# A change to a kernel

A Trainium2 kernel in Tile. Each change is traced through the code before it is run; then its result is given, and at the end why.

## The inputs

From the reference program:

~~~python
kernel_name = 'mk_conv_attn_hybrid_d2_conv_nhwc96_61e016'
~~~

The reference program's inputs, by name, type and shape:

~~~text
x: float32 [32, 56, 56, 96]
L0_conv_ln_w: float32 [96]
L0_conv_ln_b: float32 [96]
L0_conv_w_in: float32 [96, 384]
L0_conv_b_in: float32 [384]
L0_conv_conv_w: float32 [3, 3, 192, 96]
L0_conv_conv_b: float32 [96]
L1_attn_w1: float32 [192, 96]
L1_attn_bn1_gamma: float32 [192]
L1_attn_bn1_beta: float32 [192]
L1_attn_bn1_mean: float32 [192]
L1_attn_bn1_var: float32 [192]
L1_attn_r: float32 [192, 192]
L1_attn_i: float32 [192, 192]
L1_attn_rb: float32 [192]
L1_attn_ib: float32 [192]
L1_attn_w2: float32 [96, 192]
L1_attn_bn2_gamma: float32 [96]
L1_attn_bn2_beta: float32 [96]
L1_attn_bn2_mean: float32 [96]
L1_attn_bn2_var: float32 [96]
L1_ffn_W1: float32 [384, 96]
L1_ffn_b1: float32 [384]
L1_ffn_W2: float32 [96, 384]
L1_ffn_b2: float32 [96]
~~~

## The kernel

This version passes the check below.

~~~python
from contextlib import ExitStack
import numpy as np
import concourse.bass as bass
import concourse.tile as tile
from concourse import mybir
from concourse.masks import make_identity
from concourse._compat import with_exitstack
F32 = mybir.dt.float32
F16 = mybir.dt.float16
F8 = mybir.dt.float8e5
AF = mybir.ActivationFunctionType
ALU = mybir.AluOpType
AX = mybir.AxisListType
C = 96
HW = 56
N = HW * HW
N1, N2 = 112, 28
S = 56
NP = S // 2
PG = 4
NS = NP // PG
H = 192
FF = 384
WG, WC = HW // 4, 6
PAIRS = ((1, 3), (2, 4), (0, 5))
G4 = 4
NG = N2 // G4
EPS = 1e-5
LN_CHUNKS = ((0, 8), (8, 16), (16, 24), (24, 28))
LN_W, LN_B, CONV_B, B_IN, BN1, BN2, RD, RB, NPAR = 0, 1, 2, 3, 5, 13, 17, 21, 25
def width(p):
    return 2 * N2 + (p < PG)
def first(p):
    return 2 * (2 * N2 * p + min(p, PG))
@with_exitstack
def hybrid_kernel(ctx: ExitStack, tc: tile.TileContext, x, par, w_in, conv_w, w1, w2, fw1, fb1, fw2, fb2, fa, fb, ib, ia, rows6, out):
    nc = tc.nc
    nb = x.shape[0]
    const = ctx.enter_context(tc.tile_pool(name="const", bufs=1))
    ident = const.tile([128, 128], F32, name="ident")
    make_identity(nc, ident)
    mhalf = const.tile([N1, N2], F32, name="mhalf")
    nc.gpsimd.memset(mhalf, -0.5)
    fa_sb = const.tile([N1, 112], F32, name="fa_sb")
    ia_sb = const.tile([113, N1], F32, name="ia_sb")
    fb_sb = const.tile([112, first(NP)], F32, name="fb_sb")
    ib_sb = const.tile([114, NP, 112], F32, name="ib_sb")
    par_sb = const.tile([C, NPAR], F32, name="par_sb")
    convb = par_sb[:, CONV_B : CONV_B + 1]
    wv = const.tile([C + 1, WC, 3, C], F32, name="wv")
    rows6_sb = const.tile([N1, 2 * WC * WG], F32, name="rows6_sb")
    w1a = const.tile([C + 1, H], F32, name="w1a")
    w2a = const.tile([C, 2, C], F32, name="w2a")
    w1q = const.tile([C, FF], F8, name="w1q")
    w2q = const.tile([128, 3, C], F8, name="w2q")
    b1q = const.tile([128, 3], F32, name="b1q")
    b2q = const.tile([N1, G4, C], F16, name="b2q")
    xas = [const.tile([N1, 8, C + 1], F32, name=f"xa{i}") for i in range(2)]
    img = const.tile([C + 1, 2, N2 + 2, WC, WG], F32, name="img")
    ys = [const.tile([113, G4, C], F32, name=f"y{i}") for i in range(4)]
    scal = const.tile([C, 3, 2], F32, name="scal")
    xnp = ctx.enter_context(tc.tile_pool(name="xnp", bufs=2))
    sums = ctx.enter_context(tc.tile_pool(name="sums", bufs=8))
    stp = ctx.enter_context(tc.tile_pool(name="stp", bufs=3))
    psum = ctx.enter_context(tc.tile_pool(name="psum", bufs=1, space=bass.MemoryType.PSUM))
    psq = ctx.enter_context(tc.tile_pool(name="psq", bufs=2, space=bass.MemoryType.PSUM))
    def stats(t, kind, b, i):
        n = t.shape[1]
        name = f"{kind}_{b}_{i}"
        st = stp.tile([N1, n, 3], F32, tag=f"st{kind}", name=f"st_{name}")
        for j in range(0, n, 2):
            nc.vector.bn_stats(
                st[:, j : j + 2].rearrange("p j s -> p (j s)"), t[:, j : j + 2, :C].rearrange("p j c -> p c j")
            )
        var = stp.tile([N1, n], F32, tag="var", name=f"var_{name}")
        nc.vector.tensor_scalar(var, st[:, :, 2], 1.0 / C, EPS, ALU.mult, ALU.add)
        rs = sums.tile([N1, n], F32, tag=f"rs{kind}", name=f"rs_{name}")
        nc.gpsimd.tensor_tensor(rs, var, mhalf[:, :n], ALU.pow)
        return st[:, :, 1], var, rs
    def norm(t, mu_rs, b, i):
        n = t.shape[1]
        xc = xnp.tile([N1, n, C], F32, tag="xnc", name=f"xn_c_{b}_{i}")
        mu, _, rs = (v.unsqueeze(2).to_broadcast([N1, n, C]) for v in mu_rs)
        nc.gpsimd.tensor_tensor(xc, t[:, :, :C], mu, ALU.subtract)
        nc.gpsimd.tensor_tensor(xc, xc, rs, ALU.mult)
        return [xc[:, j : j + G4, :] for j in range(0, n, G4)]
    def to_channels(xs, b, g, kind):
        rows = xs.shape[2]
        ps = psum.tile([rows, G4, N1], F32, tag="tp", name=f"tp_{kind}_{b}_{g}")
        for j in range(G4):
            nc.tensor.transpose(ps[:, j, :], xs[:, j, :], ident[:N1, :N1])
        return ps
    def image(xa, n, b, j0):
        ps = psq.tile([C + 1, n, 2, WC * WG], F32, tag="q", name=f"im_{b}_{j0}")
        for j in range(n):
            nc.tensor.matmul(ps[:, j], xa[:, j, :], rows6_sb, start=True, stop=True)
        nc.scalar.copy(img[:, :, j0 + 1 : j0 + 1 + n].rearrange("c h j k g -> c j h (k g)"), ps)
    def conv(s, part, b, i):
        j0, j1 = LN_CHUNKS[i]
        n = j1 - j0
        ps = s[part] = psq.tile([C, 2, 2, n, WG], F32, tag="q", name=f"cv_{b}_{i}_{part}")
        for at, k in enumerate(PAIRS[part]):
            for dx in range(3):
                cols = img[:, :, j0 + dx : j1 + dx, k, :]
                nc.tensor.matmul(ps[:, at], wv[:, k, dx, :], cols, start=(dx == 0), stop=(dx == 2))
        if part == 0:
            m = s["m"] = work.tile([C, 2, 2, n, WG], F32, tag="m", name=f"m_{b}_{i}")
            nc.scalar.copy(m, s.pop(0))
    def conv_sums(s, b, i):
        j0, j1 = LN_CHUNKS[i]
        n = j1 - j0
        m, ps = s.pop("m"), s.pop(1)
        sd = s["sd"] = work.tile([C, 2, 2, 2, n, WG], F32, tag="sd", name=f"sd_{b}_{i}")
        nc.vector.tensor_tensor(sd[:, 0], m, ps, ALU.add)
        nc.vector.tensor_tensor(sd[:, 1], m, ps, ALU.subtract)
        s["y"] = work.tile([C, n, WG, 4, 2], F32, tag="s", name=f"s_{b}_{i}")
        conv_row(s, 1, 1, 2.0)
        conv_row(s, 2, 0, 4.0)
    def conv_row(s, r, at, scale):
        row = s["y"][:, :, :, r, :].rearrange("c j g h -> c h j g")
        nc.vector.scalar_tensor_tensor(row, s["sd"][:, at, 1], scale, s["sd"][:, at, 0], ALU.mult, ALU.add)
    def conv_silu(s):
        sd = s["sd"]
        nc.vector.tensor_tensor(sd[:, :, 0], s.pop(2), sd[:, :, 0], ALU.add)
        conv_row(s, 0, 0, 1.0)
        conv_row(s, 3, 1, 8.0)
        nc.scalar.activation(s["y"], s["y"], AF.Silu, bias=convb)
    def to_tokens(s, b, g):
        pt = psq.tile([N1, G4, C], F32, tag="q", name=f"st_{b}_{g}")
        for j in range(G4):
            nc.tensor.transpose(pt[:, j, :], s[:, j].rearrange("c r i h -> c (r i h)"), ident[:C, :C])
        return pt
    def channels(xs, b, g):
        ps = to_channels(xs, b, g, "n2")
        n2t = w3.tile([C + 1, G4, N1], F32, tag="n2t", name=f"n2t_{b}_{g}")
        nc.scalar.copy(n2t, ps)
        return n2t
    def product_a(n2t, rs, b, g, j2):
        ph = psum2.tile([N1, 2, H], F32, tag="c", name=f"ph_{b}_{g}_{j2}")
        for j in range(2):
            nc.tensor.matmul(ph[:, j, :], n2t[:, 2 * j2 + j, :], w1a, start=True, stop=True)
        h = work.tile([N1, 2, H], F32, tag="h", name=f"h_{b}_{g}_{j2}")
        for j in range(2):
            nc.scalar.activation(h[:, j], ph[:, j], AF.Relu, scale=rs[:, 2 * j2 + j : 2 * j2 + j + 1])
        return h
    def transform_a(h, u, b, g, j2):
        pa = psum2.tile([112, 2, H], F32, tag="b", name=f"pa_{b}_{g}_{j2}")
        nc.tensor.matmul(pa, fa_sb, h, start=True, stop=True)
        nc.scalar.copy(u[:, 2 * j2 : 2 * j2 + 2, :], pa)
    def forward(at, b, g, i):
        w = width(g * PG)
        px = psum2.tile([C, PG, 2, w], F32, tag="c", name=f"px_{b}_{g}_{i}")
        for j in range(PG):
            p = g * PG + j
            nc.tensor.matmul(px[:, j], at[:, j, i * C : (i + 1) * C], fb_sb[:, first(p) : first(p + 1)], start=True, stop=True)
        idg, ibi = par_sb[:, RD + 2 + i : RD + 3 + i], par_sb[:, RB + 2 + i : RB + 3 + i]
        re, im = px[:, :, 0, :], px[:, :, 1, :]
        av = work.tile([C, 3, PG, w], F32, tag="av", name=f"av_{b}_{g}_{i}")
        nc.scalar.activation(av[:, 0], im, AF.Abs, scale=idg)
        nc.scalar.activation(av[:, 2], re, AF.Identity, scale=idg, bias=ibi)
        nc.scalar.activation(av[:, 1], re, AF.Relu, scale=scal[:, 0, i : i + 1], bias=scal[:, 1, i : i + 1])
        return px, av
    def parts(px, av, b, g, i):
        w = width(g * PG)
        rd, mrd = par_sb[:, RD + i : RD + i + 1], scal[:, 2, i : i + 1]
        re, im = px[:, :, 0, :], px[:, :, 1, :]
        sv = work.tile([C, 3, PG, w], F32, tag="sv", name=f"sv_{b}_{g}_{i}")
        nc.vector.scalar_tensor_tensor(sv[:, 0], re, rd, av[:, 0], ALU.mult, ALU.add)
        nc.vector.scalar_tensor_tensor(sv[:, 1], im, mrd, av[:, 2], ALU.mult, ALU.add)
        nc.scalar.activation(sv[:, 1], sv[:, 1], AF.Relu)
        nc.vector.scalar_tensor_tensor(sv[:, 2], im, rd, av[:, 2], ALU.mult, ALU.add)
        return sv
    def relus(sv, av, gt, i):
        rb = par_sb[:, RB + i : RB + i + 1]
        nc.vector.scalar_tensor_tensor(gt[:, i, :, 0, :], sv[:, 0], rb, av[:, 1], ALU.add, ALU.max)
        nc.vector.scalar_tensor_tensor(gt[:, i, :, 1, :], sv[:, 2], 0.0, sv[:, 1], ALU.max, ALU.subtract)
    def product_w2(gt, b, g):
        k = 2 * width(g * PG)
        pg = psum2.tile([k, PG, C], F32, tag="b", name=f"pg_{b}_{g}")
        for j in range(PG):
            for i in range(2):
                lhs = gt[:, i, j].rearrange("c r k -> c (r k)")
                nc.tensor.matmul(pg[:, j, :], lhs, w2a[:, i, :], start=(i == 0), stop=(i == 1))
        gw = work.tile([k, PG, C], F32, tag="gw", name=f"gw_{b}_{g}")
        nc.scalar.copy(gw, pg)
        return gw
    def inverse(gw, b, g):
        pe = psum2.tile([112, PG, C], F32, tag="b", name=f"pe_{b}_{g}")
        for j in range(PG):
            nc.tensor.matmul(pe[:, j, :], ib_sb[: gw.shape[0], g * PG + j, :], gw[:, j, :], start=True, stop=True)
        es = work.tile([112, PG, C], F32, tag="es", name=f"es_{b}_{g}")
        nc.scalar.copy(es, pe)
        return es
    def transform_out(y, b, g):
        py = psum2.tile([N1, G4, C], F32, tag="c", name=f"py_{b}_{g}")
        nc.tensor.matmul(py, ia_sb, y, start=True, stop=True)
        return py
    def ffn_tokens(xs, b, g):
        ps = to_channels(xs, b, g, "n3")
        n3t = work.tile([C, G4 * N1], F8, tag="n3t", name=f"n3t_{b}_{g}")
        nc.vector.tensor_copy(n3t, ps.rearrange("c j p -> c (j p)"), saturate=False)
        return n3t
    def ffn_in(n3t, b, g, k):
        pf = psum.tile([128, G4 * N1], F32, tag="a", name=f"pf_{b}_{g}_{k}")
        nc.tensor.matmul(pf, w1q[:, k * 128 : (k + 1) * 128], n3t, start=True, stop=True)
        h1 = w3.tile([128, G4 * N1], F16, tag="h1", name=f"h1_{b}_{g}_{k}")
        nc.scalar.copy(h1, pf)
        return h1
    def ffn_relu(h1, hq, b, g, k):
        h2 = w3.tile([128, G4 * N1], F16, tag="h2", name=f"h2_{b}_{g}_{k}")
        nc.vector.tensor_scalar(h2, h1, b1q[:, k : k + 1], 0.0, ALU.add, ALU.max)
        nc.vector.tensor_copy(hq[:, k, :], h2, saturate=False)
    def ffn_out(hq, b, g):
        po = psum2.tile([N1, G4, C], F32, tag="b", name=f"po_{b}_{g}")
        for j in range(G4):
            for k in range(3):
                nc.tensor.matmul(
                    po[:, j, :], hq[:, k, j * N1 : (j + 1) * N1], w2q[:, k, :], start=(k == 0), stop=(k == 2)
                )
        y1 = work.tile([N1, G4, C], F16, tag="y1", name=f"y1_{b}_{g}")
        nc.scalar.copy(y1, po)
        return y1
    def ffn_add(y1, tg, o, b, g):
        y2 = work.tile([N1, G4, C], F16, tag="y2", name=f"y2_{b}_{g}")
        nc.vector.tensor_tensor(y2, y1, b2q, ALU.add)
        nc.gpsimd.tensor_tensor(o, tg, y2, ALU.add)
    class Image:
        def __init__(self, b):
            self.b = b
            self.tokens = x[b].rearrange("(p j) c -> p j c", j=N2)
            self.result = out[b].rearrange("(p j) c -> p j c", j=N2)
            self.x, self.t, self.s, self.n2t, self.hq = {}, {}, {}, {}, {}
            self.u, self.at, self.gt, self.gw, self.held = {}, {}, {}, {}, {}
            self.xa, self.xc, self.rs, self.xl, self.y = {}, [], {}, {}, {}
        def load(self, i):
            j0, j1 = LN_CHUNKS[i]
            self.t[i] = tpool.tile([N1, j1 - j0, C + 1], F32, tag=f"t{i}", name=f"t_{self.b}_{i}")
            self.x[i] = xpool.tile([N1, j1 - j0, C], F32, tag="x", name=f"x_{self.b}_{i}")
            nc.sync.dma_start(self.x[i], self.tokens[:, j0:j1, :])
        def group(self, g, tiles=None):
            return (tiles or self.t)[g // 2][:, g % 2 * G4 : (g % 2 + 1) * G4, :]
    def ended(g):
        return [g // 2] if g % 2 or g == NG - 1 else []
    def fetch(im, i):
        j0, j1 = LN_CHUNKS[i]
        im.xl[i] = xnp.tile([N1, j1 - j0, C], F32, tag="xl", name=f"xl_{im.b}_{i}")
        nc.sync.dma_start(im.xl[i], im.tokens[:, j0:j1, :])
    def take_in(im, i):
        if i + 1 < len(LN_CHUNKS):
            fetch(im, i + 1)
        xl = im.xl.pop(i)
        n = xl.shape[1]
        _, _, rs = stats(xl, "a", im.b, i)
        im.xa[i] = xas[(im.b * len(LN_CHUNKS) + i) % len(xas)]
        nc.gpsimd.tensor_tensor(im.xa[i][:, :n, :C], xl, rs.unsqueeze(2).to_broadcast([N1, n, C]), ALU.mult)
    def make_image(im, i, j, n):
        image(im.xa[i][:, j : j + n], n, im.b, LN_CHUNKS[i][0] + j)
    def make_seam(im):
        nc.scalar.copy(img[:, 1, 0], img[:, 0, N2])
        nc.scalar.copy(img[:, 0, N2 + 1], img[:, 1, 1])
    def conv_part(im, i, part):
        if part == 0:
            im.load(i)
            im.s[i] = {}
        conv(im.s[i], part, im.b, i)
    def conv_first(im, i):
        conv_sums(im.s[i], im.b, i)
    def conv_last(im, i):
        conv_silu(im.s[i])
    def conv_tokens(im, g):
        im.held["st", g] = to_tokens(im.s[g // 2]["y"][:, g % 2 * G4 :], im.b, g)
    def conv_end(im, g):
        nc.vector.tensor_tensor(im.group(g)[:, :, :C], im.held.pop(("st", g)), im.group(g, im.x), ALU.add)
        for i in ended(g):
            im.rs[i] = stats(im.t[i], "b", im.b, i)
    def deviation(im, i):
        _, var, rs = im.rs[i]
        nc.vector.tensor_tensor(im.t[i][:, :, C], var, rs, ALU.mult)
    def tokens_a(im, g):
        im.n2t[g] = channels(im.group(g), im.b, g)
    def forth(im, g, j2):
        rs = im.rs[g // 2][2][:, g % 2 * G4 : (g % 2 + 1) * G4]
        im.held["h", g, j2] = product_a(im.n2t[g], rs, im.b, g, j2)
    def forth_a(im, g, j2):
        if g + j2 == 0:
            im.da = dram.tile([N2, 112, H], F32, tag="da", name=f"da_{im.b}")
        if j2 == 0:
            im.u[g] = w3.tile([112, G4, H], F32, tag="u", name=f"u_{im.b}_{g}")
        transform_a(im.held.pop(("h", g, j2)), im.u[g], im.b, g, j2)
        if j2 == 1:
            nc.sync.dma_start(im.da[g * G4 : (g + 1) * G4].rearrange("n m c -> m n c"), im.u.pop(g))
    def fetch_a(im, g):
        if g < NS:
            im.at[g] = w3.tile([112, PG, H], F32, tag="at", name=f"at_{im.b}_{g}")
            rows = im.da.rearrange("n (k p) c -> (n k) p c", p=NP)
            nc.sync.dma_start(im.at[g], rows[:, g * PG : (g + 1) * PG, :])
    def second(im, g, i):
        im.held["px", g, i] = forward(im.at[g], im.b, g, i)
        if i == 1:
            im.at.pop(g)
            fetch_a(im, g + 3)
    def second_parts(im, g, i):
        px, av = im.held.pop(("px", g, i))
        im.held["sv", g, i] = parts(px, av, im.b, g, i), av
    def second_relus(im, g, i):
        if i == 0:
            im.gt[g] = work.tile([C, 2, PG, 2, width(g * PG)], F32, tag="gt", name=f"gt_{im.b}_{g}")
        relus(*im.held.pop(("sv", g, i)), im.gt[g], i)
    def second_w2(im, g):
        im.gw[g] = product_w2(im.gt.pop(g), im.b, g)
    def second_back(im, g):
        if g == 0:
            im.de = dram.tile([NP, 112, C], F32, tag="de", name=f"de_{im.b}")
        es = inverse(im.gw.pop(g), im.b, g)
        nc.sync.dma_start(im.de[g * PG : (g + 1) * PG].rearrange("p m c -> m p c"), es)
    def fetch_y(im, g):
        if g < NG:
            im.y[g] = ys[(im.b * NG + g) % len(ys)]
            rows = im.de.rearrange("p (k n) c -> (p k) n c", n=N2)
            nc.sync.dma_start(im.y[g][:112], rows[:, g * G4 : (g + 1) * G4, :])
    def back(im, g):
        im.held["py", g] = transform_out(im.y.pop(g), im.b, g)
        fetch_y(im, g + 3)
    def back_end(im, g):
        tg = im.group(g)[:, :, :C]
        nc.vector.tensor_tensor(tg, im.held.pop(("py", g)), tg, ALU.add)
        for i in ended(g):
            im.xc += norm(im.t[i], stats(im.t[i], "c", im.b, i), im.b, i)
    def ffn_start(im, g):
        im.held["n3", g] = ffn_tokens(im.xc[g], im.b, g)
    def ffn_first(im, g, k):
        im.held["h1", g, k] = ffn_in(im.held["n3", g], im.b, g, k)
    def ffn_middle(im, g, k):
        if k == 0:
            im.hq[g] = w3.tile([128, 3, G4 * N1], F8, tag="hq", name=f"hq_{im.b}_{g}")
        ffn_relu(im.held.pop(("h1", g, k)), im.hq[g], im.b, g, k)
    def ffn_second(im, g):
        im.held["y1", g] = ffn_out(im.hq.pop(g), im.b, g)
    def ffn_end(im, g):
        o = w3.tile([N1, G4, C], F32, tag="o", name=f"o_{im.b}_{g}")
        ffn_add(im.held.pop(("y1", g)), im.group(g)[:, :, :C], o, im.b, g)
        nc.sync.dma_start(im.result[:, g * G4 : (g + 1) * G4, :], o)
    order = []
    def plan(b):
        im = Image(b)
        def put(when, f, *args):
            order.append((b + when, len(order), lambda: f(im, *args)))
        put(MAKE - 0.3, fetch, 0)
        for i, (j0, j1) in enumerate(LN_CHUNKS):
            at = MAKE + 0.185 * i
            put(at - 0.12, take_in, i)
            for part, j in enumerate(range(0, j1 - j0, 3)):
                put(at + 0.05 * part, make_image, i, j, min(3, j1 - j0 - j))
            at = CONV + 0.185 * i
            for part in range(3):
                put(at + 0.06 * part, conv_part, i, part)
            put(at + 0.075, conv_first, i)
            put(at + 0.135, conv_last, i)
            for part, g in enumerate(range(j0 // G4, j1 // G4)):
                put(at + 0.19 + 0.07 * part, conv_tokens, g)
                put(at + 0.2 + 0.07 * part, conv_end, g)
            put(at + 0.33, deviation, i)
        put(MAKE + 0.62, make_seam)
        for g in range(NG):
            at = FIRST + 0.12 * g
            put(at - 0.06, tokens_a, g)
            for j2 in range(2):
                put(at + 0.03 * j2, forth, g, j2)
                put(at + 0.05 + 0.03 * j2, forth_a, g, j2)
            at = BACK + 0.12 * g
            put(at, back, g)
            put(at + 0.015, back_end, g)
            at = FFN + 0.12 * g
            put(at - 0.05, ffn_start, g)
            for k in range(3):
                put(at + 0.035 * k, ffn_first, g, k)
                put(at + 0.035 * k + 0.015, ffn_middle, g, k)
            put(at + 0.13, ffn_second, g)
            put(at + 0.15, ffn_end, g)
        for g in range(3):
            put(FIRST + 0.81, fetch_a, g)
            put(BACK - 0.06, fetch_y, g)
        for g in range(NS):
            at = 0.125 * g
            for i in range(2):
                put(at + 0.06 * i, second, g, i)
                put(at + 0.06 * i + 0.02, second_parts, g, i)
                put(at + 0.06 * i + 0.035, second_relus, g, i)
            put(at + 0.15, second_w2, g)
            put(at + 0.2, second_back, g)
    MAKE, CONV, FIRST, BACK, FFN = -2.06, -1.38, -0.94, 1.08, 1.4
    for b in range(nb):
        plan(b)
    order.sort(key=lambda step: step[:2])
    def run(until):
        while order and order[0][0] < until:
            order.pop(0)[2]()
    for xa in xas:
        nc.gpsimd.memset(xa[:, :, C : C + 1], 1.0)
    nc.gpsimd.memset(img[:, 0, 0], 0.0)
    nc.gpsimd.memset(img[:, 1, N2 + 1], 0.0)
    nc.scalar.dma_start(rows6_sb, rows6)
    run(CONV - 0.05)
    with tc.tile_pool(name="setup", bufs=1) as sp, tc.tile_pool(
        name="setup_ps", bufs=2, space=bass.MemoryType.PSUM
    ) as spp:
        nc.sync.dma_start(par_sb, par)
        win = sp.tile([C, H], F32, name="win")
        nc.sync.dma_start(win, w_in)
        cw = sp.tile([C, 2, 9, C], F32, name="cw")
        for g in range(2):
            nc.scalar.dma_start(cw[:, g], conv_w.rearrange("k (g d) o -> g d k o", g=2)[g])
        centre = sp.tile([C, C], F32, name="centre")
        nc.vector.tensor_scalar(centre, ident[:C, :C], -1.0 / C, None, ALU.add)
        diag = sp.tile([C, C + 1], F32, name="diag")
        nc.vector.tensor_scalar(diag[:, :C], centre, par_sb[:, LN_W : LN_W + 1], None, ALU.mult)
        nc.vector.tensor_copy(diag[:, C : C + 1], par_sb[:, LN_B : LN_B + 1])
        wt = sp.tile([C, 2, C + 1], F32, name="wt")
        for g in range(2):
            ps = spp.tile([128, 512], F32, tag="ps", name=f"ps_wt{g}")
            nc.tensor.matmul(ps[:C, : C + 1], win[:, g * C : (g + 1) * C], diag, start=True, stop=True)
            nc.vector.tensor_copy(wt[:, g, :], ps[:C, : C + 1])
            nc.vector.tensor_tensor(
                wt[:, g, C : C + 1], wt[:, g, C : C + 1], par_sb[:, B_IN + g : B_IN + g + 1], ALU.add
            )
        weff = sp.tile([C + 1, 9, C], F32, name="weff")
        for k in range(9):
            ps = spp.tile([128, 512], F32, tag="ps", name=f"ps_we{k}")
            for g in range(2):
                nc.tensor.matmul(ps[: C + 1, :C], wt[:, g, :], cw[:, g, k, :], start=(g == 0), stop=(g == 1))
            nc.vector.tensor_copy(weff[:, k, :], ps[: C + 1, :C])
        r0, r1, r2 = (weff[:, 3 * y : 3 * y + 3, :] for y in range(3))
        even = sp.tile([C + 1, 3, C], F32, name="even")
        nc.vector.tensor_scalar(wv[:, 0], r0, 0.25, None, ALU.mult)
        nc.vector.tensor_copy(wv[:, 5], r2)
        for k, s0, s1 in ((1, -1.0 / 6, -1.0 / 6), (3, 1.0 / 24, 1.0 / 12)):
            nc.vector.tensor_scalar(even, r0, s0, None, ALU.mult)
            nc.vector.scalar_tensor_tensor(even, r2, s0 if k == 1 else 4 * s0, even, ALU.mult, ALU.add)
            nc.vector.scalar_tensor_tensor(wv[:, k], r1, s1, even, ALU.mult, ALU.add)
            nc.vector.scalar_tensor_tensor(wv[:, k + 1], r1, -s1, even, ALU.mult, ALU.add)
        def bn_fold(scale, bias, at, n):
            p = par_sb[:, at : at + 4 * n]
            nc.vector.tensor_scalar(scale, p[:, 3 * n : 4 * n], EPS, None, ALU.add)
            nc.gpsimd.tensor_tensor(scale, scale, mhalf[:C, :n], ALU.pow)
            nc.vector.tensor_tensor(scale, scale, p[:, 0:n], ALU.mult)
            nc.vector.tensor_tensor(bias, p[:, 2 * n : 3 * n], scale, ALU.mult)
            nc.vector.tensor_tensor(bias, p[:, n : 2 * n], bias, ALU.subtract)
        s1 = sp.tile([C, 2], F32, name="s1")
        o1 = sp.tile([C, 2], F32, name="o1")
        bn_fold(s1, o1, BN1, 2)
        w1s = sp.tile([C, 2, C + 1], F32, name="w1s")
        nc.sync.dma_start(w1s[:, :, :C], w1.rearrange("(g h) c -> h g c", g=2))
        for g in range(2):
            nc.vector.tensor_scalar(w1s[:, g, :C], w1s[:, g, :C], s1[:, g : g + 1], None, ALU.mult)
            nc.vector.tensor_copy(w1s[:, g, C : C + 1], o1[:, g : g + 1])
            ps = spp.tile([128, 512], F32, tag="ps", name=f"ps_w1{g}")
            nc.tensor.transpose(ps[: C + 1, :C], w1s[:, g, :], ident[:C, :C])
            nc.vector.tensor_copy(w1a[:, g * C : (g + 1) * C], ps[: C + 1, :C])
        ps = spp.tile([128, 512], F32, tag="ps", name="ps_w1c")
        nc.tensor.matmul(ps[:C, :H], centre, w1a[:C], start=True, stop=True)
        nc.vector.tensor_copy(w1a[:C], ps[:C, :H])
        s2 = sp.tile([C, 1], F32, name="s2")
        o2 = sp.tile([C, 1], F32, name="o2")
        bn_fold(s2, o2, BN2, 1)
        w2s = sp.tile([C, H], F32, name="w2s")
        nc.sync.dma_start(w2s, w2)
        nc.vector.tensor_scalar(w2s, w2s, s2, None, ALU.mult)
        for g in range(2):
            ps = spp.tile([128, 512], F32, tag="ps", name=f"ps_w2{g}")
            nc.tensor.transpose(ps[:C, :C], w2s[:, g * C : (g + 1) * C], ident[:C, :C])
            nc.vector.tensor_copy(w2a[:, g, :], ps[:C, :C])
        ps = spp.tile([128, 512], F32, tag="ps", name="ps_o2")
        nc.tensor.transpose(ps[:1, :C], o2, ident[:C, :C])
        row = sp.tile([1, G4, C], F32, name="row")
        for i in range(G4):
            nc.vector.tensor_copy(row[:, i, :], ps[:1, :C])
        for y in ys:
            nc.sync.dma_start(y[112:113], row)
        nc.vector.tensor_scalar(scal[:, 0, :], par_sb[:, RD : RD + 2], 2.0, None, ALU.mult)
        nc.vector.tensor_scalar(scal[:, 1, :], par_sb[:, RB : RB + 2], 2.0, None, ALU.mult)
        nc.vector.tensor_scalar(scal[:, 2, :], par_sb[:, RD : RD + 2], -1.0, None, ALU.mult)
        f1 = sp.tile([128, 3, C], F32, name="f1")
        nc.sync.dma_start(f1, fw1.rearrange("(k h) c -> h k c", k=3))
        f2 = sp.tile([C, FF], F32, name="f2")
        nc.sync.dma_start(f2, fw2)
        for k in range(3):
            ps = spp.tile([128, 512], F32, tag="ps", name=f"ps_f1{k}")
            nc.tensor.transpose(ps[:C, :128], f1[:, k, :], ident)
            nc.vector.tensor_copy(w1q[:, k * 128 : (k + 1) * 128], ps[:C, :128], saturate=False)
            ps = spp.tile([128, 512], F32, tag="ps", name=f"ps_f2{k}")
            nc.tensor.transpose(ps[:128, :C], f2[:, k * 128 : (k + 1) * 128], ident[:C, :C])
            nc.vector.tensor_copy(w2q[:, k, :], ps[:128, :C], saturate=False)
        b1 = sp.tile([128, 3], F32, name="b1")
        nc.sync.dma_start(b1, fb1)
        b18 = sp.tile([128, 3], F8, name="b18")
        nc.vector.tensor_copy(b18, b1, saturate=False)
        nc.vector.tensor_copy(b1q, b18)
        b2 = sp.tile([N1, C], F32, name="b2")
        nc.sync.dma_start(b2, fb2.partition_broadcast(N1).squeeze(1))
        b28 = sp.tile([N1, C], F8, name="b28")
        nc.vector.tensor_copy(b28, b2, saturate=False)
        for i in range(G4):
            nc.vector.tensor_copy(b2q[:, i, :], b28)
        nc.sync.dma_start(fa_sb, fa)
        nc.sync.dma_start(ia_sb, ia)
        nc.sync.dma_start(fb_sb, fb)
        nc.scalar.dma_start(ib_sb, ib)
    tpool = ctx.enter_context(tc.tile_pool(name="tpool", bufs=3))
    xpool = ctx.enter_context(tc.tile_pool(name="xpool", bufs=2))
    work = ctx.enter_context(tc.tile_pool(name="work", bufs=2))
    w3 = ctx.enter_context(tc.tile_pool(name="w3", bufs=3))
    psum2 = ctx.enter_context(tc.tile_pool(name="psum2", bufs=2, space=bass.MemoryType.PSUM))
    dram = ctx.enter_context(tc.tile_pool(name="dram", bufs=2, space=bass.MemoryType.DRAM))
    run(nb + 4)
def dft_tables():
    n1 = np.arange(N1)
    s = np.arange(S)
    th = 2 * np.pi * np.outer(n1, s) / N1
    fa = np.stack([np.cos(th), -np.sin(th)], -1)
    fa[:, 0, 1] = np.cos(np.pi * n1)
    fa = fa.reshape(N1, NP, 2, 2).transpose(0, 2, 3, 1)
    w = np.stack([np.cos(th), -np.sin(th)], -1)
    w[:, 0, 1] = np.cos(np.pi * n1)
    ia = np.concatenate([w.transpose(1, 2, 0).reshape(2 * S, N1), np.ones((1, N1))])
    n2 = np.arange(N2)
    fb = np.zeros((N2, 2, 2, first(NP)))
    ib = np.zeros((114, NP, 2, 2, N2))
    for p in range(NP):
        f, v = np.zeros((N2, 2, 2, 2, width(p))), np.zeros((2, width(p), 2, 2, N2))
        for at in range(width(p)):
            q, k2 = divmod(at, N2)
            k1 = 2 * p + q
            lone = None
            if p == 0 and q != 1:
                lone = int(q == 0 and k2 >= N2 // 2)
                k1, k2 = lone * S, N2 // 2 if q else k2 - lone * N2 // 2
            elif q == 2:
                continue
            k = k1 + N1 * k2
            ph = 2 * np.pi * (k * n2 % N) / N
            co, si = np.cos(ph) / HW, np.sin(ph) / HW
            if k == 0 or 2 * k == N:
                si = np.zeros(N2)
            once = 0.5 if k == 0 or 2 * k == N else 1.0
            if lone is None:
                f[:, q, 0, 0, at], f[:, q, 1, 0, at] = co, si
                f[:, q, 0, 1, at], f[:, q, 1, 1, at] = -si, co
                v[0, at, q, 0], v[1, at, q, 0] = co, -si
                v[0, at, q, 1], v[1, at, q, 1] = si, co
            else:
                f[:, 0, lone, 0, at], f[:, 0, lone, 1, at] = co, -si
                v[0, at, 0, lone], v[1, at, 0, lone] = once * co, -si
        fb[..., first(p) : first(p + 1)] = f.reshape(N2, 2, 2, -1)
        ib[: 2 * width(p), p] = v.reshape(-1, 2, 2, N2)
    sums = np.array(
        [
            [4, 0, -5, 0, 1, 0],
            [0, -4, -4, 1, 1, 0],
            [0, 4, -4, -1, 1, 0],
            [0, -2, -1, 2, 1, 0],
            [0, 2, -1, -2, 1, 0],
            [0, 4, 0, -5, 0, 1],
        ]
    )
    rows6 = np.zeros((HW, 2, 2, WC, WG))
    for g in range(WG):
        for i in range(6):
            r = 4 * g + i - 1
            if 0 <= r < HW:
                for h in range(2):
                    rows6[r, h, h, :, g] = sums[:, i]
    tables = fa.reshape(N1, 112), fb.reshape(112, -1), ib.reshape(114, NP, 112), ia, rows6.reshape(N1, -1)
    return [np.ascontiguousarray(a, np.float32) for a in tables]
def kernel(**inputs):
    import concourse.bacc as bacc
    from concourse.bass_utils import run_bass_kernel_spmd
    a = {k: np.asarray(v) for k, v in inputs.items()}
    nb = a["x"].shape[0]
    def halves(v):
        return v.reshape(2, C).T
    par = [a["L0_conv_ln_w"], a["L0_conv_ln_b"], a["L0_conv_conv_b"], halves(a["L0_conv_b_in"][:H])]
    par += [halves(a[f"L1_attn_bn1_{k}"]) for k in ("gamma", "beta", "mean", "var")]
    par += [a[f"L1_attn_bn2_{k}"] for k in ("gamma", "beta", "mean", "var")]
    par += [halves(np.diagonal(a["L1_attn_r"])), halves(np.diagonal(a["L1_attn_i"]))]
    par += [halves(a["L1_attn_rb"]), halves(a["L1_attn_ib"])]
    fa, fb, ib, ia, rows6 = dft_tables()
    arrays = {
        "x": a["x"].reshape(nb, N, C),
        "par": np.concatenate([v.reshape(C, -1) for v in par], 1),
        "w_in": a["L0_conv_w_in"][:, :H],
        "conv_w": a["L0_conv_conv_w"].reshape(9, H, C),
        "w1": a["L1_attn_w1"],
        "w2": a["L1_attn_w2"],
        "fw1": a["L1_ffn_W1"],
        "fb1": a["L1_ffn_b1"].reshape(3, 128).T,
        "fw2": a["L1_ffn_W2"],
        "fb2": a["L1_ffn_b2"].reshape(1, C),
        "fa": fa,
        "fb": fb,
        "ib": ib,
        "ia": ia,
        "rows6": rows6,
    }
    nc = bacc.Bacc("TRN2", target_bir_lowering=False, num_devices=1)
    feed, args = {}, []
    for name, v in arrays.items():
        v = np.ascontiguousarray(v)
        feed[f"in_{name}"] = v
        args.append(nc.dram_tensor(f"in_{name}", v.shape, mybir.dt.from_np(v.dtype), kind="ExternalInput").ap())
    args.append(nc.dram_tensor("out_0", (nb, N, C), F32, kind="ExternalOutput").ap())
    with tile.TileContext(nc) as tc:
        hybrid_kernel(tc, *args)
    r = run_bass_kernel_spmd(nc, [feed], core_ids=[0])
    return r.results[0]["out_0"].reshape(nb, HW, HW, C)
~~~

## The check

Each version is built for the chip and then run in the instruction-level simulator with its race detector on. The run must end, and the outputs must be finite and agree with the reference within bounds. A version can fail by a data race, a semaphore race, a deadlock, NaN or inf, wrong values, a read of memory that it has not written, or a refusal by the build. The simulator fills memory that was never written with NaN and refuses most reads of bytes that still belong to an earlier tile. Tile gives a tile its slot at its first write; tiles of one tag take their slots in the order in which the code first writes them, while other ready work may be reordered; a deadlock over slots is found when the kernel is built.

## Change 1, to the kernel above

~~~diff
--- before.py
+++ after.py
@@ -246,8 +246,6 @@
         im.xl[i] = xnp.tile([N1, j1 - j0, C], F32, tag="xl", name=f"xl_{im.b}_{i}")
         nc.sync.dma_start(im.xl[i], im.tokens[:, j0:j1, :])
     def take_in(im, i):
-        if i + 1 < len(LN_CHUNKS):
-            fetch(im, i + 1)
         xl = im.xl.pop(i)
         n = xl.shape[1]
         _, _, rs = stats(xl, "a", im.b, i)
@@ -260,7 +258,6 @@
         nc.scalar.copy(img[:, 0, N2 + 1], img[:, 1, 1])
     def conv_part(im, i, part):
         if part == 0:
-            im.load(i)
             im.s[i] = {}
         conv(im.s[i], part, im.b, i)
     def conv_first(im, i):
@@ -287,8 +284,8 @@
         if j2 == 0:
             im.u[g] = w3.tile([112, G4, H], F32, tag="u", name=f"u_{im.b}_{g}")
         transform_a(im.held.pop(("h", g, j2)), im.u[g], im.b, g, j2)
-        if j2 == 1:
-            nc.sync.dma_start(im.da[g * G4 : (g + 1) * G4].rearrange("n m c -> m n c"), im.u.pop(g))
+    def store_a(im, g):
+        nc.sync.dma_start(im.da[g * G4 : (g + 1) * G4].rearrange("n m c -> m n c"), im.u.pop(g))
     def fetch_a(im, g):
         if g < NS:
             im.at[g] = w3.tile([112, PG, H], F32, tag="at", name=f"at_{im.b}_{g}")
@@ -298,7 +295,6 @@
         im.held["px", g, i] = forward(im.at[g], im.b, g, i)
         if i == 1:
             im.at.pop(g)
-            fetch_a(im, g + 3)
     def second_parts(im, g, i):
         px, av = im.held.pop(("px", g, i))
         im.held["sv", g, i] = parts(px, av, im.b, g, i), av
@@ -311,8 +307,9 @@
     def second_back(im, g):
         if g == 0:
             im.de = dram.tile([NP, 112, C], F32, tag="de", name=f"de_{im.b}")
-        es = inverse(im.gw.pop(g), im.b, g)
-        nc.sync.dma_start(im.de[g * PG : (g + 1) * PG].rearrange("p m c -> m p c"), es)
+        im.held["es", g] = inverse(im.gw.pop(g), im.b, g)
+    def store_back(im, g):
+        nc.sync.dma_start(im.de[g * PG : (g + 1) * PG].rearrange("p m c -> m p c"), im.held.pop(("es", g)))
     def fetch_y(im, g):
         if g < NG:
             im.y[g] = ys[(im.b * NG + g) % len(ys)]
@@ -320,7 +317,6 @@
             nc.sync.dma_start(im.y[g][:112], rows[:, g * G4 : (g + 1) * G4, :])
     def back(im, g):
         im.held["py", g] = transform_out(im.y.pop(g), im.b, g)
-        fetch_y(im, g + 3)
     def back_end(im, g):
         tg = im.group(g)[:, :, :C]
         nc.vector.tensor_tensor(tg, im.held.pop(("py", g)), tg, ALU.add)
@@ -337,58 +333,68 @@
     def ffn_second(im, g):
         im.held["y1", g] = ffn_out(im.hq.pop(g), im.b, g)
     def ffn_end(im, g):
-        o = w3.tile([N1, G4, C], F32, tag="o", name=f"o_{im.b}_{g}")
+        o = im.held["o", g] = w3.tile([N1, G4, C], F32, tag="o", name=f"o_{im.b}_{g}")
         ffn_add(im.held.pop(("y1", g)), im.group(g)[:, :, :C], o, im.b, g)
+    def store(im, g):
+        o = im.held.pop(("o", g))
         nc.sync.dma_start(im.result[:, g * G4 : (g + 1) * G4, :], o)
     order = []
     def plan(b):
         im = Image(b)
         def put(when, f, *args):
-            order.append((b + when, len(order), lambda: f(im, *args)))
-        put(MAKE - 0.3, fetch, 0)
+            order.append((8 * b + when, len(order), lambda: f(im, *args)))
         for i, (j0, j1) in enumerate(LN_CHUNKS):
-            at = MAKE + 0.185 * i
-            put(at - 0.12, take_in, i)
+            last = i == len(LN_CHUNKS) - 1
+            at = CONV - 8 + 2 * (i + 1)
+            ats = (-0.95, -0.7) if last else (0.2, 0.5, 0.85) if i == 2 else (0.25, 1.0, 1.5)
+            put(at + ats[0] - 2.5, fetch, i)
+            put(at + ats[0] - 1.15, take_in, i)
             for part, j in enumerate(range(0, j1 - j0, 3)):
-                put(at + 0.05 * part, make_image, i, j, min(3, j1 - j0 - j))
-            at = CONV + 0.185 * i
+                put(at + ats[part], make_image, i, j, min(3, j1 - j0 - j))
+            at = CONV + 2 * i
+            put(at + 0.6, im_load, i)
+            ats = (0, 0.35, 0.7) if last else (0, 0.5, 1.25)
             for part in range(3):
-                put(at + 0.06 * part, conv_part, i, part)
-            put(at + 0.075, conv_first, i)
-            put(at + 0.135, conv_last, i)
-            for part, g in enumerate(range(j0 // G4, j1 // G4)):
-                put(at + 0.19 + 0.07 * part, conv_tokens, g)
-                put(at + 0.2 + 0.07 * part, conv_end, g)
-            put(at + 0.33, deviation, i)
-        put(MAKE + 0.62, make_seam)
+                put(at + ats[part], conv_part, i, part)
+            put(at + ats[1] + 0.2, conv_first, i)
+            put(at + ats[2] + 0.2, conv_last, i)
+            for g, off in zip(range(j0 // G4, j1 // G4), (1.85, 2.75)):
+                put(at + off, conv_tokens, g)
+                put(at + off + 0.15, conv_end, g)
+            put(FIRST + 2 * i - 0.75, deviation, i)
+        put(CONV - 0.6, make_seam)
         for g in range(NG):
-            at = FIRST + 0.12 * g
-            put(at - 0.06, tokens_a, g)
+            at = FIRST + g
+            put(at - 0.35, tokens_a, g)
             for j2 in range(2):
-                put(at + 0.03 * j2, forth, g, j2)
-                put(at + 0.05 + 0.03 * j2, forth_a, g, j2)
-            at = BACK + 0.12 * g
+                put(at + 0.15 + 0.6 * j2, forth, g, j2)
+                put(at + 0.42 + 0.58 * j2, forth_a, g, j2)
+            put(at + 1.2, store_a, g)
+            at = BACK + g
+            put(max(BACK - 0.6, at - 2.9), fetch_y, g)
             put(at, back, g)
-            put(at + 0.015, back_end, g)
-            at = FFN + 0.12 * g
-            put(at - 0.05, ffn_start, g)
+            put(at + 0.15, back_end, g)
+            at = FFN + g
+            put(at - 0.35, ffn_start, g)
             for k in range(3):
-                put(at + 0.035 * k, ffn_first, g, k)
-                put(at + 0.035 * k + 0.015, ffn_middle, g, k)
-            put(at + 0.13, ffn_second, g)
-            put(at + 0.15, ffn_end, g)
-        for g in range(3):
-            put(FIRST + 0.81, fetch_a, g)
-            put(BACK - 0.06, fetch_y, g)
+                put(at + 0.28 * k, ffn_first, g, k)
+                put(at + 0.28 * k + 0.17, ffn_middle, g, k)
+            put(at + 1.0, ffn_second, g)
+            put(at + 1.15, ffn_end, g)
+            put(at + 1.5, store, g)
         for g in range(NS):
-            at = 0.125 * g
+            put(max(FIRST + 7.4, g - 2.4), fetch_a, g)
             for i in range(2):
-                put(at + 0.06 * i, second, g, i)
-                put(at + 0.06 * i + 0.02, second_parts, g, i)
-                put(at + 0.06 * i + 0.035, second_relus, g, i)
-            put(at + 0.15, second_w2, g)
-            put(at + 0.2, second_back, g)
-    MAKE, CONV, FIRST, BACK, FFN = -2.06, -1.38, -0.94, 1.08, 1.4
+                at = g + 0.55 * i
+                put(at, second, g, i)
+                put(at + 0.22, second_parts, g, i)
+                put(at + 0.42, second_relus, g, i)
+            put(g + 1.15, second_w2, g)
+            put(g + 1.35, second_back, g)
+            put(g + 1.55, store_back, g)
+    def im_load(im, i):
+        im.load(i)
+    CONV, FIRST, BACK, FFN = -12.3, -8, 8.38, 10.85
     for b in range(nb):
         plan(b)
     order.sort(key=lambda step: step[:2])
@@ -400,7 +406,7 @@
     nc.gpsimd.memset(img[:, 0, 0], 0.0)
     nc.gpsimd.memset(img[:, 1, N2 + 1], 0.0)
     nc.scalar.dma_start(rows6_sb, rows6)
-    run(CONV - 0.05)
+    run(CONV - 0.1)
     with tc.tile_pool(name="setup", bufs=1) as sp, tc.tile_pool(
         name="setup_ps", bufs=2, space=bass.MemoryType.PSUM
     ) as spp:
@@ -511,7 +517,7 @@
     w3 = ctx.enter_context(tc.tile_pool(name="w3", bufs=3))
     psum2 = ctx.enter_context(tc.tile_pool(name="psum2", bufs=2, space=bass.MemoryType.PSUM))
     dram = ctx.enter_context(tc.tile_pool(name="dram", bufs=2, space=bass.MemoryType.DRAM))
-    run(nb + 4)
+    run(8 * nb + 24)
 def dft_tables():
     n1 = np.arange(N1)
     s = np.arange(S)
~~~

### Trace

1. The diff by hunk.
- `take_in` no longer fetches the next chunk. `conv_part` no longer loads. Both become scheduled steps (tags `xl`, `x`, `t{i}`).
- `forth_a` loses its DMA to `da`, which becomes `store_a` (tag `u`).
- `second` and `back` lose the `g + 3` fetches (tag `at`, buffers `ys`).
- `second_back` keeps `es` in `im.held`; `store_back` writes `de`.
- `ffn_end` keeps `o` in `im.held`; `store` writes `result`.
- `plan` has new times with period 8, and `MAKE` is gone.
- `run(CONV - 0.1)` and `run(8 * nb + 24)` change. No tile shape, tag or `bufs` changes.

2. Does any step before setup use a pool or weight that is not there yet? The first run stops at -12.3 - 0.1 = -12.4. For b=0, `make_image` runs at -18.05 (first), -14.1, -13.8, -13.45 (i=2), -13.25 and -13.0 (i=3), and the seam at -12.9. `im_load` comes at -11.7 and the first conv at -12.3, both after the cut. For b=1 only `fetch` of chunk 0, at -20.55 + 8 = -12.55, falls before it, and it uses `xnp`, which exists. `im_load` is defined before `plan(b)` is called, so the name resolves.

3. Is each chunk fetched before it is taken, within two `xl` slots? Fetches are at -20.55, -18.55, -16.6, -15.75; takes at -19.2, -17.2, -15.25, -14.4. At -15.75 only chunks 2 and 3 are live. For `xas`, chunk 2 rewrites `xas[0]` at -15.25 after chunk 0's last image matmul at -16.8; chunk 3 rewrites `xas[1]` at -14.4 after -14.8; b=1 writes `xas[0]` at -11.2 after -13.45. Ordered.

4. `img` has one copy: does the next image overwrite rows before conv reads them? With c = CONV, chunk 0 reads rows 0..9 until c+1.25, chunk 1 rows 8..17 until c+3.25, chunk 2 rows 16..25 until c+5.25, chunk 3 rows 24..29 until c+6.7.
The next image writes rows 1-3 at c+2.25, 4-6 at c+3, 7-8 at c+3.5; row 8 is therefore after 3.25. Rows 9-11 go at 4.25, 12-14 at 5.0, 15-16 at 5.5, after 5.25. Rows 17-19 go at 6.2, 20-22 at 6.5, 23-24 at 6.85, after 6.7. Rows 25-27 go at 7.05 and row 28 at 7.3. The seam at 7.4 reads rows 28 and 1, both new, before the next conv at c+8. The margin at row 24 is thin, 0.15, but in the right order, and Tile orders the write after the read.

5. Tag `q`, two slots. Part 1 is held 0.5 to 0.7, part 2 from 1.25 to 1.45, token tiles 1.85 to 2.0 and 2.75 to 2.9 (0.75 to 0.9 of the next chunk); images at 0.25, 1.0, 1.5 release at once. No three meet there; a floating tie of `conv_end` with the next part 0 makes two at most.
Chunk 3 is tighter: part 2 is written at 6.7 and read by `conv_last` at 6.9; the token tile of g=5 is written at 6.75 and read at 6.9; the image at 6.85 is a third tile. Does that deadlock? The image waits for whichever of the two held slots is released first; part 2's is released by `tensor_tensor(sd[:, :, 0], s.pop(2), ...)`. That instruction needs `sd` and part 2, both older than the image tile, and nothing from the image. Ready work may be reordered ahead of a slot wait, so there is no cycle; the cost is a short stall.

6. Conv SBUF tiles. `conv_first` at +0.7 (last chunk +0.55) follows part 1; `conv_last` follows part 2. `s` for chunk 2 lives 4.7 to 6.75, chunk 3 starts at 6.55, chunk 1 ended at 4.75: two slots suffice. `x` is loaded at 2i+0.6 and read until 2i+2.9, so at most two are live.

7. Tag `t{i}`, three slots. First write is `conv_end` at -10.3+2i; last read `ffn_end` at 10.85+2i+1+1.15 = 13.0+2i. Image b+3 writes first at 13.7+2i, after it. For i=3 the span is -4.3 to 18.0, also below 24. `deviation` at -8.75+2i is after `conv_end` at -9.4+2i and before `tokens_a` at -8.35+2i, so column C is written before the transpose reads it. For `var`, three slots, only one `var_a` (-9.2) comes between writer and reader in i=0, and one in i=3 (-3.2).

8. First transform. `product_a` at +0.15 and +0.75, `transform_a` at +0.42 and +1.0: one `h` at a time. `store_a` at +1.2 pops `u` after both halves are written. The last `store_a` is -8+6+1.2 = -0.8; the first `fetch_a` is -0.6. A read of unwritten `da` is excluded.
Fetch g+3 is at g+0.6, after `second(g, 1)` at g+0.55, within three `at` slots. `da` of b ends at 3.6, and b+2 first writes at 9.2.

9. Middle. `px` is read at +0.22, relus at +0.42, second half 0.55, 0.77, 0.97, then `second_w2` at 1.15 with `gt` whole. Tag `c` sees px 0-0.22, ph 0.15, py 0.38-0.53, px 0.55-0.77, ph 0.75: two at most. Tag `b` tiles are copied out within their own step. `es` lives 1.35 to 1.55 and is popped once.
The last `store_back` is 7.55 and the first `fetch_y` 7.78. `de` is whole.

10. `ys`: fetch g+4 is at 9.48+g, after `back(g)` at 8.38+g. Fetch g=3 is at 8.48, back at 11.38. Across images, b+1 g=0 uses index 7 mod 4 = 3, last read at 11.38, refilled at 15.78; index 9 mod 4 = 1 was g=5, read at 13.38. Row 112 is untouched by the `[:112]` DMA.

11. FFN. `xc` for g=0,1 exists at 9.53, ffn_start is 10.5; g=2 needs 11.53, starts 12.5; g=6 needs 14.53, starts 16.5. `xnc`: at 14.53 chunk 1's tile ended at 13.5, so two live. `n3t` ends 11.41+g, the next but one slot is free. `hq` 0.17 to 1.0, `o` 1.15 to `store` 1.5, all filled before use. The last step for the final image is 8(nb-1)+18.35, below 8nb+24: every store runs.

12. The changed DMAs keep their queue and operands, and DMA never touches PSUM here. The Trainium skill's DMA page says one queue does not order dependent DMAs and a completion wait is needed; the `da` and `de` tiles are tracked by Tile, which supplies that wait, so splitting the steps loses none.

13. Weighing: the riskiest accesses are the `q` triple at c+6.85, closed by the independent add in `conv_silu`, and row 24 of `img`, closed by 6.85 against part 2 at 6.7. No fault was found; a pass is forecast, with the slot stall as the remaining doubt.

Verdict before the run: it passes the check (chance of passing: 88 in 100).

### Result

The version passed the check.

## Why change 1 passed

A near version read memory that it had not written, or went out of bounds:

~~~text
RuntimeError: Attempt to read data for sbuf tensor img_80 (id: 23) accessed memory that's uninitialized
~~~

From that version to this one:

~~~diff
--- before.py
+++ after.py
@@ -347,9 +347,9 @@
             last = i == len(LN_CHUNKS) - 1
             at = CONV - 8 + 2 * (i + 1)
-            put(at - 2.3, fetch, i)
-            put(at - 0.9, take_in, i)
-            ats = (1.05, 1.3) if last else (0.2, 0.5, 0.85) if i == 2 else (0.25, 1.0, 1.5)
+            ats = (-0.95, -0.7) if last else (0.2, 0.5, 0.85) if i == 2 else (0.25, 1.0, 1.5)
+            put(at + ats[0] - 2.5, fetch, i)
+            put(at + ats[0] - 1.15, take_in, i)
             for part, j in enumerate(range(0, j1 - j0, 3)):
-                put(at + ats[part] - last, make_image, i, j, min(3, j1 - j0 - j))
+                put(at + ats[part], make_image, i, j, min(3, j1 - j0 - j))
             at = CONV + 2 * i
             put(at + 0.6, im_load, i)
~~~

The place most easily broken is the seam in `img`. `make_seam` reads `img[:, 0, N2]`, row 28, which only the last `make_image` of chunk 3 writes (`j` = 3, one row).

In the passing version `at` equals `CONV` for chunk 3, and `ats = (-0.95, -0.7) if last` puts its two image steps at -13.25 and -13.0 for b = 0. `put(CONV - 0.6, make_seam)` follows at -12.9 and the first conv at -12.3. Row 28 is written, then copied, then read. The original kernel kept the same order: last image at `MAKE` + 0.605, seam at `MAKE + 0.62`.

The near version had `(1.05, 1.3)` with `- last`, which gives `CONV` + 0.05 and + 0.3, or -12.25 and -12.0. Its seam hunk is not shown as changed, so the copy at -12.9 precedes the write. The message names `img_80` as uninitialized but no instruction; likely it is the first `nc.scalar.copy` of `make_seam`. For later images the same order would copy the previous image's row 28 (not run).

The deciding rule comes from the code: `order` is sorted by time, and a read emitted before its write cannot depend on it. The message confirms only that unwritten bytes of `img` were read.

On a chip. No chip run of this version is shown, and a pass in the simulator leaves that open.

The trace in hindsight. The forecast was right. Step 4 decided it: chunk 3's rows at c+7.05 and c+7.3, "The seam at 7.4 reads rows 28 and 1, both new"; step 2 gives the same order for b = 0 (-13.0, then -12.9). Step 13 ranked row 24 and the `q` triple above this seam, whose margin is 0.1 against row 24's 0.15. The result settles the slot doubt of step 5 for the build and simulator. Step 7 leaves out one case: in i=1 a `var_a` of the next image's chunk 2 (-7.25) also comes between `conv_end` at -7.4 and `deviation` at -6.75; it is one tile again, so three slots still suffice.

To carry over. When a schedule of timed steps is rewritten, compute for the first image when each row is written and when a copy such as `make_seam` reads it, since a step sorted ahead of its writer reads unwritten or old bytes.
